# A change to a kernel

A Trainium2 kernel in Tile for eight cores. Each change is traced through the code before it is run; then its result is given, and at the end why.

## The inputs

The reference program's inputs, by name, type and shape, before any split over the cores:

~~~text
x: bfloat16 [16, 256, 32, 32]
L0_conv_gamma: bfloat16 [256]
L0_conv_beta: bfloat16 [256]
L0_conv_w_qkv: bfloat16 [768, 256]
L0_conv_b_qkv: bfloat16 [768]
L0_conv_w_proj: bfloat16 [256, 256]
L0_conv_b_proj: bfloat16 [256]
L1_conv_w1: bfloat16 [1, 2, 3, 3]
L1_conv_b1: bfloat16 [1]
L1_conv_w2: bfloat16 [1, 1, 3, 3]
L1_conv_b2: bfloat16 [1]
L2_conv_gn_w: bfloat16 [256]
L2_conv_gn_b: bfloat16 [256]
L2_conv_wq: bfloat16 [256, 256]
L2_conv_bq: bfloat16 [256]
L2_conv_wk: bfloat16 [256, 256]
L2_conv_bk: bfloat16 [256]
L2_conv_wv: bfloat16 [256, 256]
L2_conv_bv: bfloat16 [256]
L2_conv_wp: bfloat16 [256, 256]
L2_conv_bp: bfloat16 [256]
L3_conv_Wq: bfloat16 [32, 256]
L3_conv_bq: bfloat16 [32]
L3_conv_Wk: bfloat16 [32, 256]
L3_conv_bk: bfloat16 [32]
L3_conv_Wv: bfloat16 [256, 256]
L3_conv_bv: bfloat16 [256]
L3_conv_gamma: bfloat16 [1]
~~~

## The kernel

This version passes the check below. Lines that stand in the diff are not repeated here, as marked.

~~~python
# ... lines 1 to 6 stand in the diff
ALU = mybir.AluOpType
AF = mybir.ActivationFunctionType
AX = mybir.AxisListType
EPS = 1e-5
def input_shard_spec():
    return {"x": (("core_a", "core_b", "hbm"), None, None, None)}
# ... lines 13 to 209 stand in the diff
        for k in range(2):
            st = pool.tile([128, 2, 6], F32, tag="bnst", bufs=4)
# ... lines 212 to 228 stand in the diff
        nc.vector.tensor_mul(s[:], va[:], self.gam[lay][:])
        nc.vector.tensor_mul(t[:], gs[:, :, 0], s[:])
        nc.vector.tensor_sub(t[:], self.bet[lay][:], t[:])
        h = pool.tile([128, 2, 1024], BF, tag="h")
# ... lines 233 to 251 stand in the diff
                m = 2 * mp + i
                ps = self.pss.tile([128, 1024], F32, tag="S")
                for k in range(2):
                    w = h[:, k, 128 * m:128 * m + 128]
                    for nh in range(2):
# ... lines 257 to 273 stand in the diff
        for m in range(8):
            nc.tensor.matmul(u[:, 0:257], lhsT=P[:, m, 128 * n:128 * n + 128], rhs=V[:, m, 0:257],
# ... lines 276 to 294 stand in the diff
        for n in range(8):
            r = self.rec[:, b, 0, n:n + 1]
# ... lines 297 to 378 stand in the diff
                m = 2 * mp + i
                for k in range(2):
# ... lines 381 to 451 stand in the diff
~~~

## The check

Each version is built for the chip and then run in the instruction-level simulator with its race detector on. The run must end, and the outputs must be finite and agree with the reference within bounds. A version can fail by a data race, a semaphore race, a deadlock, NaN or inf, wrong values, a read of memory that it has not written, or a refusal by the build. The simulator fills memory that was never written with NaN and refuses most reads of bytes that still belong to an earlier tile. Tile gives a tile its slot at its first write; tiles of one tag take their slots in the order in which the code first writes them, while other ready work may be reordered; a deadlock over slots is found when the kernel is built.

## Change 1, to the kernel above

~~~diff
--- before.py
+++ after.py
@@ -1,6 +1,7 @@
 import numpy as np
 from concourse import mybir
 from concourse.bass import MemoryType
+from concourse.libnrt import PhysicalAddress, get_dma_mask_from_physical, logical_to_physical_core_id
 from concourse.masks import make_identity
 BF = mybir.dt.bfloat16
 F32 = mybir.dt.float32
@@ -13,197 +14,200 @@
 class Kern:
     def __init__(self, tc, ins, outs):
         self.tc, self.nc, self.ins, self.out = tc, tc.nc, ins, outs[0]
-    def setup(self, cst, stg, psg):
+    def load(self, cst):
         nc, ins = self.nc, self.ins
-        self.psg = psg
         g = nc.gpsimd
-        self.xs = []
-        for b in range(2):
-            self.xs.append(cst.tile([128, 2, 1024], BF, name=f"x{b}"))
+        self.xs = [cst.tile([128, 2, 1024], BF, name=f"x{b}") for b in range(2)]
         xin = ins["x"]
         def xload(b, k, eng):
             eng.dma_start(out=self.xs[b][:, k], in_=xin[b, 128 * k:128 * (k + 1)].rearrange("p h w -> p (h w)"))
-        xload(0, 0, nc.sync)
-        xload(0, 1, nc.scalar)
         def wload(name, n, eng):
             t = cst.tile([128, n, 256], BF, name="w_" + name)
             eng.dma_start(out=t[:], in_=ins[name].rearrange("(a p) c -> p a c", p=128))
             return t
-        wqkv = wload("L0_conv_w_qkv", 6, nc.sync)
-        wproj = wload("L0_conv_w_proj", 2, nc.scalar)
-        xload(1, 0, nc.sync)
-        xload(1, 1, nc.scalar)
-        wq2 = wload("L2_conv_wq", 2, nc.sync)
-        wk2 = wload("L2_conv_wk", 2, nc.sync)
-        wv2 = wload("L2_conv_wv", 2, nc.sync)
-        wp2 = wload("L2_conv_wp", 2, nc.scalar)
-        wv3 = wload("L3_conv_Wv", 2, nc.scalar)
-        wqk3 = cst.tile([32, 2, 256], BF, name="wqk3")
-        nc.scalar.dma_start(out=wqk3[:, 0], in_=ins["L3_conv_Wq"][:, :])
-        nc.scalar.dma_start(out=wqk3[:, 1], in_=ins["L3_conv_Wk"][:, :])
-        idf = cst.tile([128, 128], F32, name="idf")
-        make_identity(nc, idf[:])
-        ident = cst.tile([128, 128], BF, name="ident")
-        g.tensor_copy(ident[:], idf[:])
-        self.ident = ident
-        gm = cst.tile([128, 128], F32, name="gm")
-        g.memset(gm[:], 0.0)
-        for b in range(4):
-            g.memset(gm[32 * b:32 * b + 32, 32 * b:32 * b + 32], 1.0 / 32)
-        self.gm = gm
-        mhalf = cst.tile([128, 2], F32, name="mhalf")
-        g.memset(mhalf[:], -0.5)
-        self.mhalf = mhalf
-        ones1 = cst.tile([1, 128], BF, name="ones1")
-        g.memset(ones1[:], 1.0)
-        def col(name, n=2, src=None):
+        def col(name, eng, n=2):
             t = cst.tile([128, n], BF, name="c_" + name)
-            s = ins[name] if src is None else src
-            g.dma_start(out=t[:], in_=s.rearrange("(k p) -> p k", p=128))
+            eng.dma_start(out=t[:], in_=ins[name].rearrange("(k p) -> p k", p=128))
             return t
-        def colf(t, n=2):
-            f = cst.tile([128, n], F32, name=t.name + "_f")
-            g.tensor_copy(f[:], t[:])
-            return f
-        gam0 = col("L0_conv_gamma")
-        bet0 = col("L0_conv_beta")
-        bqkv = col("L0_conv_b_qkv", 6)
-        gam2 = col("L2_conv_gn_w")
-        bet2 = col("L2_conv_gn_b")
-        bq2 = col("L2_conv_bq")
-        bv2 = col("L2_conv_bv")
-        bp2 = col("L2_conv_bp")
-        bv3 = col("L3_conv_bv")
+        SP, ACT = nc.sync, nc.scalar
+        xload(0, 0, SP)
+        xload(0, 1, ACT)
+        self.wqkv = wload("L0_conv_w_qkv", 6, SP)
+        self.wproj = wload("L0_conv_w_proj", 2, ACT)
+        gam0 = col("L0_conv_gamma", SP)
+        bet0 = col("L0_conv_beta", ACT)
+        self.bqkv = col("L0_conv_b_qkv", SP, 6)
         rows = cst.tile([1, 32], BF, name="rows")
-        g.dma_start(out=rows[:, 0:18], in_=ins["L1_conv_w1"].rearrange("a b c d -> a (b c d)"))
-        g.dma_start(out=rows[:, 18:27], in_=ins["L1_conv_w2"].rearrange("a b c d -> a (b c d)"))
+        SP.dma_start(out=rows[:, 0:18], in_=ins["L1_conv_w1"].rearrange("a b c d -> a (b c d)"))
+        SP.dma_start(out=rows[:, 18:27], in_=ins["L1_conv_w2"].rearrange("a b c d -> a (b c d)"))
         g.dma_start(out=rows[:, 27:28], in_=ins["L1_conv_b1"].rearrange("(a b) -> a b", a=1))
         g.dma_start(out=rows[:, 28:29], in_=ins["L1_conv_b2"].rearrange("(a b) -> a b", a=1))
         g.dma_start(out=rows[:, 29:30], in_=ins["L3_conv_gamma"].rearrange("(a b) -> a b", a=1))
-        bprow = cst.tile([1, 256], BF, name="bprow")
-        g.dma_start(out=bprow[:], in_=ins["L0_conv_b_proj"].rearrange("(a b) -> a b", a=1))
-        bqk3 = cst.tile([128, 2], BF, name="bqk3")
-        for i in range(4):
-            g.dma_start(out=bqk3[32 * i:32 * i + 32, 0:1], in_=ins["L3_conv_bq"].rearrange("(p a) -> p a", a=1))
-            g.dma_start(out=bqk3[32 * i:32 * i + 32, 1:2], in_=ins["L3_conv_bk"].rearrange("(p a) -> p a", a=1))
-        self.gam = {0: colf(gam0), 2: colf(gam2)}
-        self.bet = {0: colf(bet0), 2: colf(bet2)}
-        self.bqk3 = colf(bqk3)
-        def fold_a(wq, wk, name):
-            t = cst.tile([128, 2, 256], BF, name=name)
-            ps = psg.tile([128, 512], F32, tag="G")
-            for k in range(2):
-                for o in range(2):
-                    nc.tensor.matmul(ps[:, 256 * k:256 * k + 256], lhsT=wq[:, o, 128 * k:128 * k + 128],
-                                     rhs=wk[:, o, :], start=(o == 0), stop=(o == 1))
-            nc.vector.tensor_copy(t[:].rearrange("p a c -> p (a c)"), ps[:])
-            return t
-        def fold_tb(wk, bq, name):
-            t = cst.tile([128, 2], F32, name=name)
-            ps = psg.tile([128, 512], F32, tag="G")
-            for j in range(2):
-                for o in range(2):
-                    nc.tensor.matmul(ps[:, j:j + 1], lhsT=wk[:, o, 128 * j:128 * j + 128], rhs=bq[:, o:o + 1],
-                                     start=(o == 0), stop=(o == 1))
-            nc.vector.tensor_copy(t[:], ps[:, 0:2])
-            return t
-        def transpose_w(w, name):
-            t = cst.tile([128, 2, 256], BF, name=name)
-            ps = psg.tile([128, 2, 256], BF, tag="G")
-            for a in range(2):
-                for b in range(2):
-                    nc.tensor.transpose(ps[:, b, 128 * a:128 * a + 128], w[:, a, 128 * b:128 * b + 128], ident[:])
-            nc.vector.tensor_copy(t[:], ps[:])
-            return t
-        def fold_b(wv, wpT, name):
-            t = cst.tile([128, 2, 256], BF, name=name)
-            ps = psg.tile([128, 512], F32, tag="G")
-            for c in range(2):
-                for v in range(2):
-                    nc.tensor.matmul(ps[:, 256 * c:256 * c + 256], lhsT=wv[:, v, 128 * c:128 * c + 128],
-                                     rhs=wpT[:, v, :], start=(v == 0), stop=(v == 1))
-            nc.vector.tensor_copy(t[:].rearrange("p a c -> p (a c)"), ps[:])
-            return t
-        self.A, self.tb, self.Bm = {}, {}, {}
-        self.A[0] = fold_a(wqkv[:, 0:2], wqkv[:, 2:4], "A0")
-        self.tb[0] = fold_tb(wqkv[:, 2:4], bqkv[:, 0:2], "tb0")
-        wpT0 = transpose_w(wproj, "wpT0")
-        self.Bm[0] = fold_b(wqkv[:, 4:6], wpT0, "Bm0")
-        bvb = stg.tile([128, 2, 128], BF, name="bvb")
-        for v in range(2):
-            g.tensor_copy(bvb[:, v], bqkv[:, 4 + v:5 + v].to_broadcast([128, 128]))
-        ps = psg.tile([128, 512], F32, tag="G")
-        for v in range(2):
-            nc.tensor.matmul(ps[:, 0:256], lhsT=bvb[:, v], rhs=wpT0[:, v], start=(v == 0), stop=False)
-        nc.tensor.matmul(ps[:, 0:256], lhsT=ones1[:], rhs=bprow[:], start=False, stop=True)
-        self.vb0 = cst.tile([128, 2, 256], F32, name="vb0")
-        for i in range(2):
-            nc.vector.tensor_copy(self.vb0[:, i], ps[:, 0:256])
-        ps = psg.tile([128, 512], F32, tag="G")
-        nc.tensor.matmul(ps[:, 0:30], lhsT=ones1[:], rhs=rows[:, 0:30], start=True, stop=True)
-        sc = cst.tile([128, 32], F32, name="sc")
-        nc.vector.tensor_copy(sc[:, 0:30], ps[:, 0:30])
-        self.b1, self.gam3 = sc[:, 27:28], sc[:, 29:30]
-        nb2 = cst.tile([128, 1], F32, name="nb2")
-        nc.vector.tensor_scalar(nb2[:], sc[:, 28:29], -1.0, None, ALU.mult)
-        self.nb2 = nb2
+        self.rows = rows
+        self.bprow = cst.tile([1, 256], BF, name="bprow")
+        g.dma_start(out=self.bprow[:], in_=ins["L0_conv_b_proj"].rearrange("(a b) -> a b", a=1))
+        xload(1, 0, SP)
+        xload(1, 1, ACT)
+        self.wq2 = wload("L2_conv_wq", 2, SP)
+        self.wk2 = wload("L2_conv_wk", 2, SP)
+        self.wv2 = wload("L2_conv_wv", 2, SP)
+        self.wp2 = wload("L2_conv_wp", 2, SP)
+        self.wv3 = wload("L3_conv_Wv", 2, SP)
+        self.wqk3 = cst.tile([32, 2, 256], BF, name="wqk3")
+        SP.dma_start(out=self.wqk3[:, 0], in_=ins["L3_conv_Wq"][:, :])
+        SP.dma_start(out=self.wqk3[:, 1], in_=ins["L3_conv_Wk"][:, :])
+        gam2 = col("L2_conv_gn_w", SP)
+        bet2 = col("L2_conv_gn_b", SP)
+        self.bq2 = col("L2_conv_bq", SP)
+        self.bv2 = col("L2_conv_bv", SP)
+        self.bp2 = col("L2_conv_bp", SP)
+        self.bv3 = col("L3_conv_bv", SP)
+        self.bqk = cst.tile([32, 2], BF, name="bqk")
+        SP.dma_start(out=self.bqk[:, 0:1], in_=ins["L3_conv_bq"].rearrange("(p a) -> p a", a=1))
+        SP.dma_start(out=self.bqk[:, 1:2], in_=ins["L3_conv_bk"].rearrange("(p a) -> p a", a=1))
+        self.gam = {0: gam0, 2: gam2}
+        self.bet = {0: bet0, 2: bet2}
+    def consts(self, cst, stg):
+        nc = self.nc
+        g = nc.gpsimd
+        self.cst, self.stg = cst, stg
+        idf = stg.tile([128, 128], F32, name="idf")
+        make_identity(nc, idf[:])
+        self.ident = cst.tile([128, 128], BF, name="ident")
+        nc.vector.tensor_copy(self.ident[:], idf[:])
+        self.gm = cst.tile([128, 128], F32, name="gm")
+        nc.vector.memset(self.gm[:], 0.0)
+        for b in range(4):
+            nc.vector.memset(self.gm[32 * b:32 * b + 32, 32 * b:32 * b + 32], 1.0 / 32)
+        self.mhalf = cst.tile([128, 2], F32, name="mhalf")
+        g.memset(self.mhalf[:], -0.5)
+        self.ones1 = cst.tile([1, 128], BF, name="ones1")
+        nc.vector.memset(self.ones1[:], 1.0)
         ew = 450
-        e = stg.tile([128, 3, ew + 30], BF, name="e")
-        g.memset(e[:], 0.0)
+        e = stg.tile([128, 3, 480], BF, name="e")
+        nc.vector.memset(e[:], 0.0)
         for d in range(3):
             g.affine_select(out=e[:, d, 0:ew], in_=e[:, d, 0:ew], compare_op=ALU.not_equal, fill=1.0, base=161,
                             pattern=[[-1, ew]], channel_multiplier=1)
         ev = e[:].rearrange("p d (a b) -> p d a b", b=32)
         g.memset(ev[:, 0, :, 0:1], 0.0)
         g.memset(ev[:, 2, :, 1:2], 0.0)
-        self.kt = []
-        for ch in range(3):
-            ps = psg.tile([128, 512], F32, tag="G")
-            n = 0
-            for dh in (-1, 0, 1):
-                for dw in (-1, 0, 1):
-                    wi = 9 * ch + 3 * (dh + 1) + dw + 1
-                    si = stg.tile([128, 128], BF, tag="si", bufs=4)
-                    g.tensor_scalar(si[:], ident[:], sc[:, wi:wi + 1], None, ALU.mult)
-                    st = 33 + 32 * dh + dw
-                    nc.tensor.matmul(ps[:, 0:384], lhsT=si[:], rhs=e[:, dw + 1, st:st + 384], start=(n == 0), stop=(n == 8))
-                    n += 1
-            kt = cst.tile([128, 3, 128], BF, name=f"kt{ch}")
-            nc.vector.tensor_scalar(kt[:].rearrange("p a c -> p (a c)"), ps[:, 0:384],
-                                    1.0 / 256 if ch == 0 else 1.0, None, ALU.mult)
-            self.kt.append(kt)
-        self.A[2] = fold_a(wq2, wk2, "A2")
-        self.tb[2] = fold_tb(wk2, bq2, "tb2")
-        wpT2 = transpose_w(wp2, "wpT2")
-        self.Bm[2] = fold_b(wv2, wpT2, "Bm2")
-        ps = psg.tile([128, 512], F32, tag="G")
-        for j in range(2):
-            for v in range(2):
-                nc.tensor.matmul(ps[:, j:j + 1], lhsT=wpT2[:, v, 128 * j:128 * j + 128], rhs=bv2[:, v:v + 1],
-                                 start=(v == 0), stop=(v == 1))
-        self.pb2 = cst.tile([128, 2], F32, name="pb2")
-        nc.vector.tensor_add(self.pb2[:], ps[:, 0:2], bp2[:])
-        self.wvT3 = transpose_w(wv3, "wvT3")
-        self.wqkT = cst.tile([128, 2, 2, 4, 32], BF, name="wqkT")
-        ps = psg.tile([128, 2, 2, 32], BF, tag="G")
+        self.e = e
+        self.vs = []
         for i in range(2):
-            for k in range(2):
-                nc.tensor.transpose(ps[:, i, k, :], wqk3[:, i, 128 * k:128 * k + 128], ident[0:32, 0:32])
-        for c in range(4):
-            nc.vector.tensor_copy(self.wqkT[:, :, :, c, :], ps[:])
-        self.gbv3 = cst.tile([128, 2], F32, name="gbv3")
-        nc.vector.tensor_scalar(self.gbv3[:], bv3[:], self.gam3, None, ALU.mult)
-        self.vs = []
-        for i in range(3):
             v = cst.tile([128, 8, 258], BF, name=f"v{i}")
             g.memset(v[:, :, 256:257], 1.0)
             self.vs.append(v)
-        self.nv = 0
         self.rec = cst.tile([128, 2, 3, 8], F32, name="rec")
-    def next_v(self):
-        v = self.vs[self.nv % 3]
-        self.nv += 1
-        return v
+        self.A, self.tb, self.Bm = {}, {}, {}
+    def fold_a(self, wq, wk, name):
+        nc = self.nc
+        t = self.cst.tile([128, 2, 256], BF, name=name)
+        ps = self.psg.tile([128, 512], F32, tag="G")
+        for k in range(2):
+            for o in range(2):
+                nc.tensor.matmul(ps[:, 256 * k:256 * k + 256], lhsT=wq[:, o, 128 * k:128 * k + 128],
+                                 rhs=wk[:, o, :], start=(o == 0), stop=(o == 1))
+        nc.scalar.activation(t[:].rearrange("p a c -> p (a c)"), ps[:], AF.Copy)
+        return t
+    def fold_cols(self, w, vec, name, add=None):
+        nc = self.nc
+        t = self.cst.tile([128, 2], F32, name=name)
+        ps = self.psg.tile([128, 512], F32, tag="G")
+        for j in range(2):
+            for o in range(2):
+                nc.tensor.matmul(ps[:, j:j + 1], lhsT=w[:, o, 128 * j:128 * j + 128], rhs=vec[:, o:o + 1],
+                                 start=(o == 0), stop=(o == 1))
+        if add is None:
+            nc.vector.tensor_copy(t[:], ps[:, 0:2])
+        else:
+            nc.vector.tensor_add(t[:], ps[:, 0:2], add[:])
+        return t
+    def transpose_w(self, w, name):
+        nc = self.nc
+        t = self.cst.tile([128, 2, 256], BF, name=name)
+        ps = self.psg.tile([128, 2, 256], BF, tag="G")
+        for a in range(2):
+            for b in range(2):
+                nc.tensor.transpose(ps[:, b, 128 * a:128 * a + 128], w[:, a, 128 * b:128 * b + 128], self.ident[:])
+        nc.scalar.activation(t[:], ps[:], AF.Copy)
+        return t
+    def fold_b(self, wv, wpT, name):
+        return self.fold_a(wv, wpT, name)
+    def setup0(self):
+        nc = self.nc
+        wqkv, bqkv = self.wqkv, self.bqkv
+        self.A[0] = self.fold_a(wqkv[:, 0:2], wqkv[:, 2:4], "A0")
+        self.tb[0] = self.fold_cols(wqkv[:, 2:4], bqkv[:, 0:2], "tb0")
+        self.wpT0 = self.transpose_w(self.wproj, "wpT0")
+        self.Bm[0] = self.fold_b(wqkv[:, 4:6], self.wpT0, "Bm0")
+        bvb = self.stg.tile([128, 2, 128], BF, name="bvb")
+        for v in range(2):
+            nc.vector.tensor_copy(bvb[:, v], bqkv[:, 4 + v:5 + v].to_broadcast([128, 128]))
+        ps = self.psg.tile([128, 512], F32, tag="G")
+        for v in range(2):
+            nc.tensor.matmul(ps[:, 0:256], lhsT=bvb[:, v], rhs=self.wpT0[:, v], start=(v == 0), stop=False)
+        nc.tensor.matmul(ps[:, 0:256], lhsT=self.ones1[:], rhs=self.bprow[:], start=False, stop=True)
+        self.vb0 = self.cst.tile([128, 2, 256], F32, name="vb0")
+        for i in range(2):
+            nc.scalar.activation(self.vb0[:, i], ps[:, 0:256], AF.Copy)
+    def setup1(self):
+        nc, cst = self.nc, self.cst
+        ps = self.psg.tile([128, 512], F32, tag="G")
+        nc.tensor.matmul(ps[:, 0:30], lhsT=self.ones1[:], rhs=self.rows[:, 0:30], start=True, stop=True)
+        sc = cst.tile([128, 32], F32, name="sc")
+        nc.vector.tensor_copy(sc[:, 0:30], ps[:, 0:30])
+        self.b1, self.gam3 = sc[:, 27:28], sc[:, 29:30]
+        self.nb2 = cst.tile([128, 1], F32, name="nb2")
+        nc.vector.tensor_scalar(self.nb2[:], sc[:, 28:29], -1.0, None, ALU.mult)
+        self.kt = []
+        for ch in range(3):
+            ps = self.psg.tile([128, 512], F32, tag="G")
+            si = self.stg.tile([128, 9, 128], BF, tag="si", bufs=2)
+            for t in range(9):
+                dh, dw = t // 3 - 1, t % 3 - 1
+                wi = 9 * ch + t
+                if t % 3 != 2:
+                    nc.scalar.activation(si[:, t], self.ident[:], AF.Copy, scale=sc[:, wi:wi + 1])
+                else:
+                    nc.vector.tensor_scalar(si[:, t], self.ident[:], sc[:, wi:wi + 1], None, ALU.mult)
+            for t in range(9):
+                dh, dw = t // 3 - 1, t % 3 - 1
+                st = 33 + 32 * dh + dw
+                nc.tensor.matmul(ps[:, 0:384], lhsT=si[:, t], rhs=self.e[:, dw + 1, st:st + 384], start=(t == 0), stop=(t == 8))
+            kt = cst.tile([128, 3, 128], BF, name=f"kt{ch}")
+            nc.scalar.activation(kt[:].rearrange("p a c -> p (a c)"), ps[:, 0:384], AF.Copy,
+                                 scale=1.0 / 256 if ch == 0 else 1.0)
+            self.kt.append(kt)
+    def setup2(self):
+        self.A[2] = self.fold_a(self.wq2, self.wk2, "A2")
+        yield 0.5
+        self.tb[2] = self.fold_cols(self.wk2, self.bq2, "tb2")
+        wpT2 = self.transpose_w(self.wp2, "wpT2")
+        yield 0.4
+        self.Bm[2] = self.fold_b(self.wv2, wpT2, "Bm2")
+        self.pb2 = self.fold_cols(wpT2, self.bv2, "pb2", add=self.bp2)
+        yield 0.6
+    def setup3(self):
+        nc, cst = self.nc, self.cst
+        self.wvT3 = self.transpose_w(self.wv3, "wvT3")
+        self.wqkT = cst.tile([128, 2, 2, 4, 32], BF, name="wqkT")
+        ps = self.psg.tile([128, 2, 2, 32], BF, tag="G")
+        for i in range(2):
+            for k in range(2):
+                nc.tensor.transpose(ps[:, i, k, :], self.wqk3[:, i, 128 * k:128 * k + 128], self.ident[0:32, 0:32])
+        for c in range(4):
+            nc.vector.tensor_copy(self.wqkT[:, :, :, c, :], ps[:])
+        rep = self.stg.tile([32, 4, 32], BF, name="rep")
+        for c in range(4):
+            nc.vector.tensor_copy(rep[:, c], self.ident[0:32, 0:32])
+        ps = self.psg.tile([128, 512], F32, tag="G")
+        nc.tensor.matmul(ps[:, 0:2], lhsT=rep[:].rearrange("p a b -> p (a b)"), rhs=self.bqk[:], start=True, stop=True)
+        self.bqk3 = cst.tile([128, 2], F32, name="bqk3")
+        nc.vector.tensor_copy(self.bqk3[:], ps[:, 0:2])
+        self.gbv3 = cst.tile([128, 2], F32, name="gbv3")
+        nc.vector.tensor_scalar(self.gbv3[:], self.bv3[:], self.gam3, None, ALU.mult)
+        yield 0.5
     def group_norm(self, x, lay, pool):
         nc = self.nc
         mv = pool.tile([128, 2, 2], F32, tag="mv")
@@ -212,17 +216,14 @@
             for c in range(2):
                 nc.vector.bn_stats(st[:, c], x[:, k, 512 * c:512 * c + 512])
             nc.vector.bn_aggr(mv[:, k], st[:].rearrange("p a b -> p (a b)"))
-        m2 = pool.tile([128, 2], F32, tag="m2")
-        nc.vector.tensor_mul(m2[:], mv[:, :, 0], mv[:, :, 0])
-        nc.vector.tensor_add(mv[:, :, 1], mv[:, :, 1], m2[:])
+            nc.vector.scalar_tensor_tensor(mv[:, k, 1:2], mv[:, k, 0:1], mv[:, k, 0:1], mv[:, k, 1:2], ALU.mult, ALU.add)
         ps = self.psg.tile([128, 512], F32, tag="G")
         nc.tensor.matmul(ps[:, 0:4], lhsT=self.gm[:], rhs=mv[:].rearrange("p a b -> p (a b)"), start=True, stop=True)
         gs = pool.tile([128, 2, 2], F32, tag="gs")
         nc.vector.tensor_copy(gs[:].rearrange("p a b -> p (a b)"), ps[:, 0:4])
         va = pool.tile([128, 2], F32, tag="va")
         nc.vector.tensor_mul(va[:], gs[:, :, 0], gs[:, :, 0])
-        nc.vector.tensor_sub(va[:], gs[:, :, 1], va[:])
-        nc.vector.tensor_scalar(va[:], va[:], EPS, None, ALU.add)
+        nc.vector.scalar_tensor_tensor(va[:], gs[:, :, 1], EPS, va[:], ALU.add, ALU.subtract)
         nc.gpsimd.tensor_tensor(va[:], va[:], self.mhalf[:], ALU.pow)
         s = pool.tile([128, 2], F32, tag="s")
         t = pool.tile([128, 2], F32, tag="t")
@@ -233,19 +234,23 @@
         for k in range(2):
             nc.vector.tensor_scalar(h[:, k], x[:, k], s[:, k:k + 1], t[:, k:k + 1], ALU.mult, ALU.add)
         return h
-    def attn_scores(self, h, lay, pool):
+    def attn_scores(self, b, h, lay, pool, res, between=None):
         nc = self.nc
         A, Bm = self.A[lay], self.Bm[lay]
         T = pool.tile([128, 2, 1024], BF, tag="T")
-        for j in range(2):
-            for nh in range(2):
+        for nh in range(2):
+            for j in range(2):
                 ps = self.psg.tile([128, 512], F32, tag="G")
                 for k in range(2):
                     nc.tensor.matmul(ps[:], lhsT=A[:, k, 128 * j:128 * j + 128], rhs=h[:, k, 512 * nh:512 * nh + 512],
                                      start=(k == 0), stop=(k == 1))
-                nc.scalar.activation(T[:, j, 512 * nh:512 * nh + 512], ps[:], AF.Identity, bias=self.tb[lay][:, j:j + 1])
+                if j == 0:
+                    nc.scalar.activation(T[:, j, 512 * nh:512 * nh + 512], ps[:], AF.Identity, bias=self.tb[lay][:, j:j + 1])
+                else:
+                    nc.vector.tensor_scalar(T[:, j, 512 * nh:512 * nh + 512], ps[:], self.tb[lay][:, j:j + 1], None, ALU.add)
+                yield 0.43
         P = pool.tile([128, 8, 1024], BF, tag="P")
-        V = self.next_v()
+        V = self.vs[b]
         for mp in range(4):
             pv = self.psg.tile([128, 512], F32, tag="G")
             for i in range(2):
@@ -257,17 +262,19 @@
                         nc.tensor.matmul(ps[:, 512 * nh:512 * nh + 512], lhsT=w, rhs=T[:, k, 512 * nh:512 * nh + 512],
                                          start=(k == 0), stop=(k == 1))
                 nc.scalar.activation(P[:, m], ps[:], AF.Exp, scale=1.0 / 16)
-            for i in range(2):
-                m = 2 * mp + i
                 for k in range(2):
                     nc.tensor.matmul(pv[:, 256 * i:256 * i + 256], lhsT=h[:, k, 128 * m:128 * m + 128], rhs=Bm[:, k],
                                      start=(k == 0), stop=(k == 1))
-            dst = V[:, 2 * mp:2 * mp + 2, 0:256]
-            if lay == 0:
-                nc.vector.tensor_add(dst, pv[:].rearrange("p (a c) -> p a c", a=2), self.vb0[:])
-            else:
-                nc.vector.tensor_copy(dst, pv[:].rearrange("p (a c) -> p a c", a=2))
-        return P, V
+                if between is not None:
+                    between(m)
+                if i == 1:
+                    dst = V[:, 2 * mp:2 * mp + 2, 0:256]
+                    if lay == 0:
+                        nc.vector.tensor_add(dst, pv[:].rearrange("p (a c) -> p a c", a=2), self.vb0[:])
+                    else:
+                        nc.vector.tensor_copy(dst, pv[:].rearrange("p (a c) -> p a c", a=2))
+                yield 1.1
+        res += [P, V]
     def pv(self, P, V, n, r):
         nc = self.nc
         u = self.psu.tile([128, 512], F32, tag="U")
@@ -276,19 +283,29 @@
                              start=(m == 0), stop=(m == 7))
         nc.vector.reciprocal(r, u[:, 256:257])
         return u
-    def layer0(self, b, pool):
+    def layer0(self, b, pool, res):
         nc = self.nc
         x = self.xs[b]
-        xT = pool.tile([128, 8, 256], BF, tag="xT")
-        for q in range(2):
-            ps = self.psg.tile([128, 4, 256], BF, tag="G")
-            for i in range(4):
-                for k in range(2):
-                    n = 4 * q + i
-                    nc.tensor.transpose(ps[:, i, 128 * k:128 * k + 128], x[:, k, 128 * n:128 * n + 128], self.ident[:])
-            nc.vector.tensor_copy(xT[:, 4 * q:4 * q + 4], ps[:])
         h = self.group_norm(x, 0, pool)
-        P, V = self.attn_scores(h, 0, pool)
+        if b == 0:
+            self.setup0()
+        yield 3.0
+        xT = pool.tile([128, 8, 256], BF, tag="xT", bufs=1)
+        hold = []
+        def xt(m):
+            if m % 4 == 0:
+                t = self.psg.tile([128, 4, 256], BF, tag="G", name="xtps")
+                hold[:] = [t]
+            for k in range(2):
+                nc.tensor.transpose(hold[0][:, m % 4, 128 * k:128 * k + 128], x[:, k, 128 * m:128 * m + 128], self.ident[:])
+            if m % 4 == 3:
+                nc.vector.tensor_copy(xT[:, m - 3:m + 1], hold[0][:])
+        att = []
+        yield from self.attn_scores(b, h, 0, pool, att)
+        P, V = att
+        for m in range(8):
+            xt(m)
+        yield 0.9
         y = pool.tile([128, 8, 256], BF, tag="y")
         ys = pool.tile([128, 8], F32, tag="ys")
         ym = pool.tile([128, 8], F32, tag="ym")
@@ -297,82 +314,113 @@
             u = self.pv(P, V, n, r)
             nc.vector.scalar_tensor_tensor(y[:, n], u[:, 0:256], r, xT[:, n], ALU.mult, ALU.add,
                                            accum_out=ys[:, n:n + 1])
-            if n % 4 == 3:
-                nc.vector.tensor_reduce(ym[:, n - 3:n + 1], y[:, n - 3:n + 1], AX.X, ALU.max)
-        return y, ys, ym
+            if n % 2 == 1:
+                nc.vector.tensor_reduce(ym[:, n - 1:n + 1], y[:, n - 1:n + 1], AX.X, ALU.max)
+            yield 0.87
+        res += [y, ys, ym]
     def conv(self, ps, src, kt, start, stop):
         nc = self.nc
         for t in range(3):
             nc.tensor.matmul(ps, lhsT=kt[:, t], rhs=src[:, 2 - t:10 - t], start=(start and t == 0), stop=(stop and t == 2))
-    def layer1(self, b, y, ys, ym, pool):
+    def layer1(self, b, y, ys, ym, pool, res):
         nc = self.nc
         cin = pool.tile([128, 3, 10], BF, tag="cin")
         nc.gpsimd.memset(cin[:], 0.0)
         nc.vector.tensor_copy(cin[:, 0, 1:9], ys[:])
         nc.vector.tensor_copy(cin[:, 1, 1:9], ym[:])
+        w12 = pool.tile([128, 8], F32, tag="w12")
+        nc.vector.scalar_tensor_tensor(w12[:], ys[:], 1.0 / 256, ym[:], ALU.mult, ALU.add)
+        yield 2.0
         ps = self.psg.tile([128, 512], F32, tag="G")
         self.conv(ps[:, 0:8], cin[:, 0], self.kt[0], True, False)
         self.conv(ps[:, 0:8], cin[:, 1], self.kt[1], False, True)
         w3 = pool.tile([128, 8], F32, tag="w3")
         nc.vector.tensor_scalar(w3[:], ps[:, 0:8], self.b1, 0.0, ALU.add, ALU.max)
-        w12 = pool.tile([128, 8], F32, tag="w12")
-        nc.vector.scalar_tensor_tensor(w12[:], ys[:], 1.0 / 256, ym[:], ALU.mult, ALU.add)
         nc.vector.tensor_add(cin[:, 2, 1:9], w12[:], w3[:])
+        yield 1.5
         ps = self.psg.tile([128, 512], F32, tag="G")
         self.conv(ps[:, 0:8], cin[:, 2], self.kt[2], True, True)
         w = pool.tile([128, 8], F32, tag="w")
         nc.scalar.activation(w[:], ps[:, 0:8], AF.Exp, scale=-1.0, bias=self.nb2[:])
         nc.vector.tensor_scalar(w[:], w[:], 1.0, None, ALU.add)
         nc.vector.reciprocal(w[:], w[:])
-        dg = pool.tile([128, 8, 128], BF, tag="dg")
+        dg = pool.tile([128, 8, 128], BF, tag="dg", bufs=1)
         for n in range(8):
             nc.vector.tensor_scalar(dg[:, n], self.ident[:], w[:, n:n + 1], None, ALU.mult)
+        yield 2.5
         z = pool.tile([128, 2, 1024], BF, tag="z")
-        for q in range(2):
-            for k in range(2):
+        for k in range(2):
+            for q in range(2):
                 ps = self.psg.tile([128, 512], F32, tag="G")
                 for i in range(4):
                     n = 4 * q + i
                     nc.tensor.matmul(ps[:, 128 * i:128 * i + 128], lhsT=y[:, n, 128 * k:128 * k + 128], rhs=dg[:, n],
                                      start=True, stop=True)
                 nc.scalar.activation(z[:, k, 512 * q:512 * q + 512], ps[:], AF.Copy)
-        return z
+                yield 0.3
+        res.append(z)
     def back(self, ub, q, k):
         ps = self.psg.tile([128, 512], BF, tag="G")
         for i in range(4):
             self.nc.tensor.transpose(ps[:, 128 * i:128 * i + 128], ub[:, 4 * q + i, 128 * k:128 * k + 128], self.ident[:])
         return ps
-    def layer2(self, b, z, pool):
+    def layer2(self, b, z, pool, res):
         nc = self.nc
         h = self.group_norm(z, 2, pool)
-        P, V = self.attn_scores(h, 2, pool)
-        ub = pool.tile([128, 8, 256], BF, tag="ub")
+        yield 4.5
+        att = []
+        yield from self.attn_scores(b, h, 2, pool, att)
+        P, V = att
+        ub = pool.tile([128, 8, 256], BF, tag="ub", bufs=1)
         z3 = pool.tile([128, 2, 1024], BF, tag="z3")
         for q in range(2):
             for i in range(4):
                 n = 4 * q + i
                 r = self.rec[:, b, 1, n:n + 1]
                 u = self.pv(P, V, n, r)
-                nc.vector.tensor_scalar(ub[:, n], u[:, 0:256], r, None, ALU.mult)
+                nc.scalar.activation(ub[:, n], u[:, 0:256], AF.Copy, scale=r)
+                yield 0.87
+            if q == 1:
+                yield 0.8
             for k in range(2):
                 ps = self.back(ub, q, k)
                 nc.vector.scalar_tensor_tensor(z3[:, k, 512 * q:512 * q + 512], ps[:], self.pb2[:, k:k + 1],
                                                z[:, k, 512 * q:512 * q + 512], ALU.add, ALU.add)
-        return z3
-    def layer3(self, b, z3, pool, o):
-        nc = self.nc
-        qk = []
-        for i in range(2):
-            t = pool.tile([128, 1024], BF, tag=f"qk{i}")
-            for nh in range(2):
+                yield 0.3
+        res.append(z3)
+    def layer3(self, b, z3, pool, o, done):
+        nc = self.nc
+        qk = [pool.tile([128, 1024], BF, tag=f"qk{i}", bufs=1, name=f"qk{i}") for i in range(2)]
+        yield 0.5
+        for nh in range(2):
+            for i in (1, 0):
                 ps = self.psg.tile([128, 512], F32, tag="G")
                 for k in range(2):
                     nc.tensor.matmul(ps[:], lhsT=self.wqkT[:, i, k].rearrange("p a d -> p (a d)"),
                                      rhs=z3[:, k, 512 * nh:512 * nh + 512], start=(k == 0), stop=(k == 1))
-                nc.vector.tensor_scalar(t[:, 512 * nh:512 * nh + 512], ps[:], self.bqk3[:, i:i + 1], None, ALU.add)
-            qk.append(t)
+                if i == 0:
+                    nc.vector.tensor_scalar(qk[i][:, 512 * nh:512 * nh + 512], ps[:], self.bqk3[:, i:i + 1], None, ALU.add)
+                else:
+                    nc.scalar.activation(qk[i][:, 512 * nh:512 * nh + 512], ps[:], AF.Identity, bias=self.bqk3[:, i:i + 1])
+                yield 0.43
         q4, k4 = qk
-        V = self.next_v()
+        V = self.vs[b]
+        P = pool.tile([128, 8, 1024], BF, tag="P")
+        ub = pool.tile([128, 8, 256], BF, tag="ub", bufs=1)
+        w = 1024 // len(o)
+        qpo = 4 // len(o)
+        def scores(qt):
+            for g in range(2):
+                ps = self.pss.tile([128, 4, 256], F32, tag="S")
+                for i in (0, 2, 1, 3):
+                    m = 4 * g + i
+                    rg = 32 * (2 * (g % 2) + i // 2)
+                    nc.tensor.matmul(ps[:, i], lhsT=k4[rg:rg + 32, 128 * m:128 * m + 128],
+                                     rhs=q4[rg:rg + 32, 256 * qt:256 * qt + 256], start=True, stop=True)
+                dst = P[:, 4 * g:4 * g + 4, 256 * qt:256 * qt + 256]
+                nc.scalar.activation(dst, ps[:], AF.Exp, scale=float(32 ** -0.5))
+                nc.vector.tensor_scalar(dst, dst, float(np.exp(-10.0)), float(np.exp(10.0)), ALU.max, ALU.min)
+        scores(0)
         for mp in range(4):
             pv = self.psg.tile([128, 512], F32, tag="G")
             for i in range(2):
@@ -381,71 +429,105 @@
                     nc.tensor.matmul(pv[:, 256 * i:256 * i + 256], lhsT=z3[:, k, 128 * m:128 * m + 128], rhs=self.wvT3[:, k],
                                      start=(k == 0), stop=(k == 1))
             nc.vector.tensor_copy(V[:, 2 * mp:2 * mp + 2, 0:256], pv[:].rearrange("p (a c) -> p a c", a=2))
-        P = pool.tile([128, 8, 1024], BF, tag="P")
-        ub = pool.tile([128, 8, 256], BF, tag="ub")
-        for nh in range(2):
-            for mp in range(4):
-                ps = self.pss.tile([128, 2, 512], F32, tag="S")
-                for i in range(2):
-                    m = 2 * mp + i
-                    rg = 32 * (m % 4)
-                    nc.tensor.matmul(ps[:, i], lhsT=k4[rg:rg + 32, 128 * m:128 * m + 128],
-                                     rhs=q4[rg:rg + 32, 512 * nh:512 * nh + 512], start=True, stop=True)
-                dst = P[:, 2 * mp:2 * mp + 2, 512 * nh:512 * nh + 512]
-                nc.scalar.activation(dst, ps[:], AF.Exp, scale=float(32 ** -0.5))
-                nc.vector.tensor_scalar(dst, dst, float(np.exp(-10.0)), float(np.exp(10.0)), ALU.max, ALU.min)
-            for i in range(4):
-                n = 4 * nh + i
+            yield 0.43
+        for qt in range(4):
+            if qt < 3:
+                scores(qt + 1)
+                yield 0.5
+            for i in range(2):
+                n = 2 * qt + i
                 r = self.rec[:, b, 2, n:n + 1]
                 u = self.pv(P, V, n, r)
                 rg = pool.tile([128, 1], F32, tag="rg", bufs=4)
                 nc.vector.tensor_scalar(rg[:], r, self.gam3, None, ALU.mult)
-                nc.vector.tensor_scalar(ub[:, n], u[:, 0:256], rg[:], None, ALU.mult)
+                nc.scalar.activation(ub[:, n], u[:, 0:256], AF.Copy, scale=rg[:])
+                yield 0.87
+            ps = self.psg.tile([128, 2, 256], BF, tag="G")
             for k in range(2):
-                ps = self.back(ub, nh, k)
-                nc.vector.scalar_tensor_tensor(o[nh][:, k], ps[:], self.gbv3[:, k:k + 1],
-                                               z3[:, k, 512 * nh:512 * nh + 512], ALU.add, ALU.add)
-    def gather(self, cc, b, nh, o, every, sem):
-        nc = self.nc
-        cc.remote_dma_broadcast_einops(every[:], o[:].rearrange("p a c -> p (a c)"), remote_sem=sem,
-                                        repeat="R p f -> S R p f" if b == 0 else "R p f -> S p R f")
-    def store(self, cc, b, nh, every, sem):
-        nc = self.nc
-        cc.wait_inc(sem, 16, acquire=[every[:]])
-        for k in range(2):
-            for r in range(8):
-                dst = self.out[2 * r + b, 128 * k:128 * k + 128].rearrange("p h w -> p (h w)")[:, 512 * nh:512 * nh + 512]
-                src = every[r, :, 512 * k:512 * k + 512] if b == 0 else every[:, r, 512 * k:512 * k + 512]
-                nc.sync.dma_start(out=dst, in_=src)
+                for i in range(2):
+                    n = 2 * qt + i
+                    nc.tensor.transpose(ps[:, k, 128 * i:128 * i + 128], ub[:, n, 128 * k:128 * k + 128], self.ident[:])
+            for k in range(2):
+                oi, of = qt // qpo, 256 * (qt % qpo)
+                nc.vector.scalar_tensor_tensor(o[oi][:, k, of:of + 256], ps[:, k], self.gbv3[:, k:k + 1],
+                                               z3[:, k, 256 * qt:256 * qt + 256], ALU.add, ALU.add)
+            if (qt + 1) % qpo == 0:
+                done(qt // qpo)
+            yield 0.3
+    def gather(self, cc, b, i, o, recv, sem):
+        nc, tc = self.nc, self.tc
+        w = o[i].shape[-1]
+        def dst(r):
+            return self.out[2 * r + b].rearrange("(k p) h w -> p k (h w)", p=128)[:, :, w * i:w * i + w]
+        for arm in tc.SwitchCoreId([mybir.EngineType.Pool, mybir.EngineType.SP], n=128):
+            rank = arm.logical % 8
+            root = logical_to_physical_core_id(arm.logical - rank, arm.node_id_4, trn_type="TRN2")
+            pa = PhysicalAddress.from_phys(root)
+            if rank:
+                mask = get_dma_mask_from_physical(arm.pa.phys, root)
+                cc.remote_dma(recv[rank - 1], o[i][:], remote_sem=sem, pid=pa.pnc, routing_id=pa.rid, dma_engine_mask=mask)
+                continue
+            senders = [logical_to_physical_core_id(arm.logical + r, arm.node_id_4, trn_type="TRN2") for r in range(1, 8)]
+            total = sum(get_dma_mask_from_physical(p, root).bit_count() for p in senders)
+            cc.wait_entry_barrier(synchronizes=[recv[0]])
+            cc.wait_inc(sem, total, acquire=recv)
+            nc.sync.dma_start(out=dst(0), in_=o[i][:])
+            for r in range(1, 8):
+                nc.sync.dma_start(out=dst(r), in_=recv[r - 1])
+class ImagePool:
+    def __init__(self, pool, b):
+        self.pool, self.b = pool, b
+    def tile(self, shape, dtype, tag, bufs=1, name=None):
+        return self.pool.tile(shape, dtype, tag=f"{tag}_{self.b}", name=f"{tag}_{self.b}", bufs=bufs)
+def interleave(gens):
+    live = [[c, g] for c, g in gens]
+    while live:
+        live.sort(key=lambda e: e[0])
+        try:
+            live[0][0] += next(live[0][1])
+        except StopIteration:
+            live.pop(0)
 def kernel(tc, ins, outs):
     nc = tc.nc
     kn = Kern(tc, ins, outs)
     with (
         tc.sbuf_pool(name="cst", bufs=1) as cst,
         tc.sbuf_pool(name="stg", bufs=1) as stg,
-        tc.sbuf_pool(name="work", bufs=2) as pool,
+        tc.sbuf_pool(name="work", bufs=1) as work,
         tc.tile_pool(name="dr", bufs=1, space=MemoryType.DRAM) as dr,
         tc.psum_pool(name="pss", bufs=2) as pss,
         tc.psum_pool(name="psu", bufs=2) as psu,
         tc.psum_pool(name="psg", bufs=2) as psg,
     ):
-        kn.pss, kn.psu = pss, psu
-        kn.setup(cst, stg, psg)
-        every = [[dr.tile([8, 128, 1024], BF, name=f"every0{nh}") for nh in range(2)],
-                 [cst.tile([128, 8, 1024], BF, name=f"every1{nh}") for nh in range(2)]]
-        o = [[cst.tile([128, 2, 512], BF, name=f"o{b}{nh}") for nh in range(2)] for b in range(2)]
-        y, z, z3 = {}, {}, {}
+        kn.pss, kn.psu, kn.psg = pss, psu, psg
+        kn.load(cst)
+        kn.consts(cst, stg)
+        slices = [2, 4]
+        o, recv = [], []
         for b in range(2):
-            y[b] = kn.layer0(b, pool)
-        for b in range(2):
-            z[b] = kn.layer1(b, *y[b], pool)
-            z3[b] = kn.layer2(b, z[b], pool)
-        with tc.collective(replica_groups=[list(range(8))], shared_outs=[every[b][nh][:] for b in range(2) for nh in range(2)],
-                           sems=4) as cc:
-            for b in range(2):
-                kn.layer3(b, z3[b], pool, o[b])
-                for nh in range(2):
-                    kn.gather(cc, b, nh, o[b][nh], every[b][nh], cc.sems[2 * b + nh])
-            for b in range(2):
-                for nh in range(2):
-                    kn.store(cc, b, nh, every[b][nh], cc.sems[2 * b + nh])
+            w = 1024 // slices[b]
+            o.append([cst.tile([128, 2, w], BF, name=f"o{b}{i}") for i in range(slices[b])])
+            if b == 0:
+                tiles = [dr.tile([7, 128, 2, w], BF, name=f"recv{b}{i}") for i in range(slices[b])]
+                recv.append([[t[r] for r in range(7)] for t in tiles])
+            else:
+                tiles = [cst.tile([128, 7, 2, w], BF, name=f"recv{b}{i}") for i in range(slices[b])]
+                recv.append([[t[:, r] for r in range(7)] for t in tiles])
+            kn.recv_tiles = getattr(kn, "recv_tiles", []) + [t[:] for t in tiles]
+        with tc.collective(replica_groups=[list(range(8))], shared_outs=kn.recv_tiles, sems=sum(slices)) as cc:
+            def image(b):
+                pool = ImagePool(work, b)
+                r0, r1, r2 = [], [], []
+                yield from kn.layer0(b, pool, r0)
+                if b == 0:
+                    kn.setup1()
+                yield from kn.layer1(b, *r0, pool, r1)
+                if b == 0:
+                    yield from kn.setup2()
+                yield from kn.layer2(b, r1[0], pool, r2)
+                if b == 0:
+                    yield from kn.setup3()
+                def done(i):
+                    kn.gather(cc, b, i, o[b], recv[b][i], cc.sems[sum(slices[:b]) + i])
+                yield from kn.layer3(b, r2[0], pool, o[b], done)
+            interleave([(0.0, image(0)), (13.0, image(1))])
~~~

### Trace

1. Inventory, in diff order.
 - Imports: three routing names.
 - `load`: DMAs move from Pool to SP and ACT; gamma and beta stay bf16; new tile `bqk` [32,2].
 - `consts`: `idf` moves to `stg`; `vs` drops from 3 tiles to 2.
 - `fold_*`, `transpose_w`: become methods, tag `G`, some evacuation moved to ACT.
 - `setup0..3`: called late; `si` becomes [128,9,128] with bufs=2; `rep` matmul builds `bqk3`.
 - `group_norm`: two fused operations.
 - `attn_scores`: a generator holding `pv` over a yield.
 - `layer0..3`: generators; `xT` is built after the scores; layer 3 works in quarters.
 - `gather`: senders write to rank 0, which stores; six semaphores.
 - `ImagePool`, `interleave`, `kernel`: per-image tags, bufs=1, and slices [2,4].

2. Are setup results present in Python before use? `image(0)` runs `group_norm`, `setup0`, then yields 3.0; `image(1)` starts at 13.0. Image 0 layer 0 costs 3.0 + 1.72 + 8.8 + 0.9 + 6.96 = 21.38, then `setup1` runs. Image 1 reaches layer 1 at 34.38, so `kt`, `b1` and `nb2` exist. `setup2` ends near 30.08; image 1 enters layer 2 at 41.58. `setup3` ends near 54.56; image 1 enters layer 3 near 65.56. Every attribute is set in time, and data dependencies follow the tiles.

3. PSUM space: `S` is 4 KiB, two banks, twice: 4 banks. `U` takes 2 and `G` takes 2. Total 8. `xtps` [128,4,256] bf16 is exactly 2048 bytes, one bank.

4. Can `G` deadlock while `pv` is held over `yield 1.1`? At i=0 image 0 takes one slot and the other image uses the second. If both hold `pv`, the next resumed generator writes its i=1 half and copies to `V` before taking any new `G`. `between` is None, so no transpose tile is taken meanwhile. In `xt` the tile spans m=0..3 with no yield inside. With slots taken from a free pool, at most one is held per image at a yield, and a holder needs none to finish.

5. Accumulation in that `pv` bank: i=0 runs k=0 start, k=1 stop; i=1 then starts at columns 256..511. The second start clears bits after group 0 is closed, and data remains, which the Trainium skill's PSUM page states (bits are cleared, not data). The other image writes other banks meanwhile.

6. Layer 3 row tiles: `rg = 32 * (2 * (g % 2) + i // 2)`. For g=0: i=0,1 use rows 0 in bank 0 of the tile (256 fp32 each, 2 KiB together); i=2,3 use rows 32 in bank 1. For g=1: rows 64 and 96. The skill warns that two row tiles writing one bank collide; here each bank sees only one row tile, and slot reuse waits on the Exp read. The earlier order 0,2,1,3 is harmless.

7. Values in layer 3: `wqkT` replicates over c, so every 32-row group of `k4` and `q4` holds the same projection. `rep` as lhsT [32,128] times `bqk` [32,2] gives row 32c+d = bqk[d]; both columns are loaded. For qt=3 with b=0: qpo=2, oi=1, of=256; b=1: qpo=1, oi=3, of=0. `o` widths 512 and 256 match. `scores(qt+1)` writes other columns of `P` than `pv` for qt reads.

8. `group_norm`: mean*mean + var, then (E + EPS) - mean². Both equal the old chain. A bf16 `gam` in `tensor_mul` is converted on read.

9. Reuse of one `V` per image: layer 2 rewrites columns 0:256 after the layer 0 `pv` matmuls read them; the tile history orders this. Column 256 is memset once and `pv` reads 0:257 only. `P_b`, `h_b` and `ub_b` with bufs=1 are rewritten after their last readers, which depend on nothing later.

10. `nc.scalar.activation(..., AF.Copy, scale=r)`: ACTIVATE takes scale as a [128,1] pointer, and `r` is fp32 SBUF written by `reciprocal`. `ps` and `u` reads by ACT from PSUM are legal. Whether this builder accepts a pointer scale with Copy is not printed.

11. `si` in `setup1`: 9 slices, ACT for t%3 in {0,1}, DVE for 2; all are written before the 9 matmuls. Three `si` tiles over two slots: ch=2 waits for ch=0's matmuls.

12. SBUF: `cst` about 77 KiB including 28 KiB of `recv1*`; `stg` about 9; `work` about 51 per image, 102. Near 188 of 208 KiB.

13. `gather` count: a sender passes `dma_engine_mask`, the root sums `bit_count()` of the same function over seven senders. Old code waited 16 for eight senders, two each, which agrees with counting engines rather than 16 per DMA. Waiting for the sum means all increments arrived, so sharing one semaphore is sound. Each gather has its own index: b=0 uses 0,1; b=1 uses 2..5; `sems=6`.

14. Remote addresses: rank r writes `recv[r-1]`, the root reads `recv[r-1]` into `dst(r)`; regions are disjoint. Shapes are [128,2,w] on both sides. Does a sender write before the root is ready? `recv` is used once for each slice, so there is no earlier reader. The explicit barrier sits in the root arm; whether `remote_dma` waits on entry itself is not printed.

15. Can the root's wait block others? Senders wait on nothing that the root produces after entry. Pool work of image 1 (the `pow` in layer 2, near 41.58) precedes image 0's first `done` in code. No cycle is visible.

16. Ranks 1 to 7 no longer write `self.out`, whereas before each core stored all 16 images. If outputs of all cores were checked, these would be unwritten. No output sharding is printed; `dst(r)` covers all rows on rank 0. This remains the main doubt.

17. Weighing: slot, bank, value and count checks close. The riskiest new access is the root's read of `recv`, closed by `cc.wait_inc(sem, total, acquire=recv)`. Remaining risk lies in unprinted routing calls and root-only output. The forecast is a pass.

Verdict before the run: it passes the check (chance of passing: 68 in 100).

### Result

The version passed the check.

## Why change 1 passed

A near version deadlocked:

~~~text
concourse.bass_interp.DeadlockException: Deadlock detected!
Tile ub_1353 (needed by I-1440, InstActivation from kernel.py::448) is waiting for a slot of tag 'ub' (without tag= or offset=, a tile's tag is its name) of pool 'work' (bufs=1); all of that tag's slots are held by ub_1339.
Tile u_1477 (needed by I-1478, InstMatmult from kernel.py::287) is waiting for a slot of tag 'U' of pool 'psu' (bufs=2); all of that tag's slots are held by u_1428, u_1452.
If the tiles on a line above must be live at the same time, raise bufs= for their tag or give some of them another tag.
[cut]
~~~

From that version to this one (the hunks that bear on the fault; 6 others are left out):

~~~diff
--- before.py
+++ after.py
@@ -375,5 +370,5 @@
         yield 4.5
         att = []
-        yield from self.attn_scores(h, 2, pool, att)
+        yield from self.attn_scores(b, h, 2, pool, att)
         P, V = att
         ub = pool.tile([128, 8, 256], BF, tag="ub", bufs=1)
@@ -410,5 +405,5 @@
                 yield 0.43
         q4, k4 = qk
-        V = self.next_v()
+        V = self.vs[b]
         P = pool.tile([128, 8, 1024], BF, tag="P")
         ub = pool.tile([128, 8, 256], BF, tag="ub", bufs=1)
@@ -480,4 +475,9 @@
             for r in range(1, 8):
                 nc.sync.dma_start(out=dst(r), in_=recv[r - 1])
+class ImagePool:
+    def __init__(self, pool, b):
+        self.pool, self.b = pool, b
+    def tile(self, shape, dtype, tag, bufs=1, name=None):
+        return self.pool.tile(shape, dtype, tag=f"{tag}_{self.b}", name=f"{tag}_{self.b}", bufs=bufs)
 def interleave(gens):
     live = [[c, g] for c, g in gens]
@@ -517,4 +517,5 @@
         with tc.collective(replica_groups=[list(range(8))], shared_outs=kn.recv_tiles, sems=sum(slices)) as cc:
             def image(b):
+                pool = ImagePool(work, b)
                 r0, r1, r2 = [], [], []
                 yield from kn.layer0(b, pool, r0)
~~~

The place most likely to break is the `ub` slot. `layer2` and `layer3` both take `ub` with `bufs=1`, and `interleave` runs the two images through them at once. By the printed yields, image 1 reaches the `ub` line of `layer2` at 13 + 43.6 = 56.60, makes its last write of `ub` near 63.29 and leaves `layer2` at 65.56, after the last transposes. Image 0 calls `layer3`'s `ub` at 56.78 and first writes it near 59.0.

In the near version both came from one pool under one tag. The message has `ub_1353`, needed by `kernel.py::448` (counted from the printed hunk lines, `layer3`'s `nc.scalar.activation(ub[:, n], u[:, 0:256], AF.Copy, scale=rg[:])`), waiting for `ub_1339`, likely image 1's. That tile is freed only after later `pv` results are written and transposed. Image 0's `u` tiles cannot be evacuated without `ub_1353`. Likely they fill or help fill tag `U`, held by `u_1428, u_1452`, so `u_1477` has no slot. The cut message does not name the images.

The deciding rule is the message's: tiles of one tag that must live together need more `bufs` or separate tags. `tag=f"{tag}_{self.b}"` and `pool = ImagePool(work, b)` give each image its own slot. Within an image, `layer3` starts after `layer2`'s last transposes are written in the code. The original kernel ran the images one after another per layer, with `ub` at `bufs=2`.

On a chip. No chip run of this version is shown, and a pass in the simulator leaves that open.

The trace in hindsight. Step 9 comes nearest: "`ub_b` with bufs=1 are rewritten after their last readers" holds within an image. It never asks what one shared tag would do while images interleave. Step 4 tests slot deadlock on `G` alone; `U`, which the near version's message names beside `ub`, goes unexamined. Step 17 names the wrong riskiest access, "the root's read of `recv`".

Step 6 is false in "The earlier order 0,2,1,3": that order is the new code's; the old loop was `for i in range(2)`.

Step 15 weighs the Pool order of a wait, but `cc.wait_inc` without blocking only declares the count and itself holds no engine; later accesses to the acquired buffers wait.

Steps 10, 14 and 16 left doubts on unprinted lines; the pass settles them for this check: pointer scale builds, entry ordering holds, root-only output is accepted.

To carry over. When two instruction streams are interleaved over pools with `bufs=1`, list for each tag whether both streams' tiles are live together, and follow what each waiting writer holds, here the `U` PSUM slots, back to the holder.
